# A change to a kernel

A Trainium2 kernel in raw Bass. Each change is traced through the code before it is run; then its result is given, and at the end why.

## The inputs

From the reference program:

~~~python
kernel_name = 'mk_adj_preln_d2_adj_r2_c246d4'
~~~

The reference program's inputs, by name, type and shape:

~~~text
x: float32 [32, 256, 512]
adj: float32 [256, 256]
L0_gnn_W_lang: float32 [512, 512]
L0_gnn_W_grav: float32 [512, 512]
L0_gnn_W_V: float32 [512, 512]
L0_gnn_W_O: float32 [512, 512]
L0_gnn_gate_logit: float32 []
L0_gnn_log_sigma: float32 []
L1_gnn_bias: float32 [512]
~~~

## The kernel

This version passes the check below. Parts that the changes do not touch are left out, as marked.

~~~python
from contextlib import ExitStack
import concourse.bass as bass
from concourse import mybir
F32 = mybir.dt.float32
F32R = mybir.dt.float32r
ALU = mybir.AluOpType
ACT = mybir.ActivationFunctionType
P = 128
LN_EPS = 1e-5
EPS = 1e-8
def adjacency_block(nc, x, adj, w_lang_t, w_grav_t, w_v, w_o_t, gate_logit, log_sigma, bias, out):
    B, N, D = x.shape
    DC = D // P
    NC = N // P
    GP = 2
    C = GP * NC
    PAIRS = B // GP
    assert (D, N) == (512, 256) and PAIRS % 2 == 0 and PAIRS >= 4 and DC == C == 4
    x_pairs = x.rearrange("(p g) (k r) d -> p r (g k) d", g=GP, r=P)
    out_pairs = out.rearrange("(p g) (k r) d -> p r (g k) d", g=GP, r=P)
    with ExitStack() as ctx:
        def sb(name, shape, dt=F32):
            return ctx.enter_context(nc.sbuf_tensor(name, shape, dt))
        def hi_lo(name, shape):
            return [sb(name + "_hi", shape, F32R), sb(name + "_lo", shape, F32R)]
        def sem(name):
            return ctx.enter_context(nc.semaphore(name))
        ring = [ctx.enter_context(nc.psum_tensor(f"ring{j}", [P, 512], F32)) for j in range(3)]
        rows = ctx.enter_context(nc.psum_tensor("rows", [P, GP, N], F32))
        gram_l = [ctx.enter_context(nc.psum_tensor(f"gram_l{b}", [P, NC, N], F32)) for b in range(GP)]
        gram_g = [ctx.enter_context(nc.psum_tensor(f"gram_g{b}", [P, NC, N], F32)) for b in range(GP)]
        k_turned = gram_l
        PLACES = [(name, j) for name in ("zl_lo", "zg_lo", "x1_ready", "v_lo") for j in range(4)]
        TURNS_AND_OUTPUTS = [("hT_lo", 0), ("hT_lo", 1), ("out_ready", 0), ("hT_lo", 2), ("out_ready", 1), ("hT_lo", 3),
                             ("out_ready", 2), ("out_ready", 3)]
        H_TURNED = {0: gram_l[0], 1: gram_l[1], 3: gram_l[0]}
# ... lines 37 to 50 left out
        w_lang = hi_lo("w_lang", [P, DC, D])
        w_grav = hi_lo("w_grav", [P, DC, D])
        w_vo = hi_lo("w_vo", [P, DC, D])
        x_in = [sb(f"x_in{i}", [P, C, D]) for i in range(2)]
        x1 = sb("x1", [P, C, D])
        h = sb("h", [P, C, D])
        hT = hi_lo("hT", [P, DC, C * P])
        zl_parts = sb("zl_parts", [P, 2, DC, C * P], F32R)
        zg_parts = sb("zg_parts", [P, 2, DC, C * P], F32R)
        zl = [zl_parts[:, 1], zl_parts[:, 0]]
        zg = [zg_parts[:, 1], zg_parts[:, 0]]
# ... lines 62 to 65 left out
        blocks_l = sb("blocks_l", [P, GP, 2, P])
        blocks_g = sb("blocks_g", [P, GP, 2, P])
        kT = [hi_lo(f"kT{b}", [P, NC, N]) for b in range(GP)]
        h1s = hi_lo("h1s", [P, C, D])
# ... lines 70 to 74 left out
        st0, st1 = sb("st0", [P, C, 6]), sb("st1", [P, C, 6])
        mv0, mv1 = sb("mv0", [P, C, 2]), sb("mv1", [P, C, 2])
        ve0, rs0, nm0 = col("ve0"), col("rs0"), col("nm0")
        ve1, rs1, nm1 = col("ve1"), col("rs1"), col("nm1")
        nrm2, nrm2c, rn, sq = col("nrm2"), col("nrm2c"), col("rn"), col("sq")
        rn_s = [col("rn_hi", dt=F32R), col("rn_lo", dt=F32R)]
        sq_s = [col("sq_hi", dt=F32R), col("sq_lo", dt=F32R)]
# ... lines 82 to 97 left out
        S = {n: sem(n) for n in names}
        def after(eng, name, per, p, n):
            value = per * p + n
            if isinstance(value, int) and value <= 0:
                return
            eng.wait_ge(S[name], value)
        def standing_alone(eng):
            eng.sem_inc(S["wait_carrier"], 1)
        f = lambda t: t.bitcast(F32)
        def pairs(eng, one_pair):
            one_pair(0, 0, first=True)
            with eng.Fori(0, (PAIRS - 2) // 2) as turn:
                one_pair(2 * turn + 1, 1)
                one_pair(2 * turn + 2, 0)
            one_pair(PAIRS - 1, 1, last=True)
        def ring_bank(name, j):
            if name == "hT_lo" and j in H_TURNED:
                return H_TURNED[j][:].rearrange("p k n -> p (k n)")
            return ring[place_of(name, j) % 3][:]
        flat = lambda bank: bank[:].rearrange("p k n -> p (k n)")
        LAST = {
            ("x1_ready", 0): (flat(gram_g[0]), ("y_lin", GP, PAIRS - 1, 1)),
            ("x1_ready", 1): (flat(gram_g[1]), ("y_lin", GP, PAIRS - 1, 2)),
            ("x1_ready", 2): (ring_bank("out_ready", 1), ("out_ready", C, PAIRS - 1, 2)),
            ("x1_ready", 3): (ring_bank("out_ready", 2), ("out_ready", C, PAIRS - 1, 3)),
            ("out_ready", 0): (ring_bank("out_ready", 3), ("out_ready", C, PAIRS - 1, 4)),
            ("out_ready", 1): (flat(rows), ("sqb", 1, PAIRS - 1, 1)),
            ("out_ready", 2): (flat(gram_l[0]), ("kT_lo", GP, PAIRS - 1, 1)),
            ("out_ready", 3): (flat(gram_l[1]), ("kT_lo", GP, PAIRS - 1, 2)),
        }
        def result_bank(name, j, p):
            return LAST[name, j][0] if isinstance(p, int) and p == PAIRS - 1 else ring_bank(name, j)
        block = ctx.enter_context(nc.Block())
        @block.sync
        def _(sp):
            def load(p, par, c):
                sp.dma_start(x_in[par][:, c, :], x_pairs[p][:, c, :]).then_inc(S[f"ld_x_{c}"], 16)
            for c in range(C):
                load(0, 0, c)
# ... lines 137 to 144 left out
            sp.dma_start(raw_o[:], by_rows(w_o_t)).then_inc(S["ld_wo"], 16)
            sp.wait_ge(S["c_wv_lo"], 1)
            for c in range(C):
                load(1, 1, c)
            def store(q, c):
                after(sp, "out_ready", C, q + 1, c + 1)
                sp.dma_start(out_pairs[q][:, c, :], x1[:, c, :]).then_inc(S[f"st_out_{c}"], 16)
            def one_pair(p, par, first=False, last=False):
                if not first:
                    for c in range(C):
                        if not last:
                            after(sp, "x_moved", C, p - 1, c + 1)
                            load(p + 1, 1 - par, c)
                    for c in range(C):
                        store(p - 1, c)
            pairs(sp, one_pair)
            for c in range(C):
                store(PAIRS - 1, c)
            for c in range(C):
                sp.wait_ge(S[f"st_out_{c}"], 16 + 16 * PAIRS)
        @block.tensor
        def _(pe):
            def product(dst, lhs, rhs, terms, then=None):
                todo = [(lhs(a, t), rhs(b, t)) for t in range(terms) for a, b in ((0, 0), (0, 1), (1, 0))]
                for n, (l, r) in enumerate(todo):
                    mm = pe.matmul(dst, l, r, start=(n == 0), stop=(n == len(todo) - 1))
                if then is not None:
                    mm.then_inc(S[then], 1)
# ... lines 173 to 193 left out
            def project_z(p, reader, w, done, split=None):
                for j in range(DC):
                    dst = bank(reader, j, p)
                    if split is not None:
                        pe.wait_ge(S[split], j + 1)
                    product(dst, lambda a, t: w[a][:, t, j * P:(j + 1) * P], lambda b, t: hT[b][:, t, :], DC, done)
            def project_v(p, js, first):
                for j in js:
                    dst = bank("v_lo", j, p, ("c_vo_lo", 0, 0, DC) if first and j < 3 else None)
                    product(dst, lambda a, t: hT[a][:, t, j * P:(j + 1) * P], lambda b, t: w_vo[b][:, t, :], DC, "mm_v")
# ... lines 204 to 208 left out
                    mm = pe.matmul(dst[b][:, 1, :], z[0][:, t, (c + 1) * P:(c + 2) * P],
                                   parts[:, :, t, (c + 1) * P:(c + 2) * P], start=(t == 0), stop=(t == DC - 1))
                mm.then_inc(S[done], 1)
            def mirror(p, dst, blocks, copied, done):
                for b in range(GP):
                    after(pe, copied, GP, p, b + 1)
                    pe.matmul(dst[b][:, 1, P:2 * P], blocks[:, b, 1, :], ident[:], is_transpose=True,
                              start=False, stop=True, skip_group_check=True)
                    pe.transpose(dst[b][:, 1, 0:P], blocks[:, b, 0, :], ident[:]).then_inc(S[done], 1)
            def spread(done):
                for a in range(2):
                    mm = pe.matmul(rows[:].rearrange("p a n -> p (a n)"), ones_r[:], diag[a][:].rearrange("p c r -> p (c r)"),
                                   start=(a == 0), stop=(a == 1))
                mm.then_inc(S[done], 1)
            def turn_k(q, bs=range(GP)):
                for b in bs:
                    after(pe, "k_ready", GP, q, b + 1)
                    for m in range(NC):
                        for k in range(NC):
                            mm = pe.transpose(k_turned[b][:, m, k * P:(k + 1) * P], kl[b][:, k, m * P:(m + 1) * P], ident[:])
                    mm.then_inc(S["mm_kt"], 1)
            def last_bank(name, j):
                dst, read = LAST[name, j]
                after(pe, *read)
                return dst
            def attend(p, js=range(C)):
                for j in js:
                    b, k = divmod(j, NC)
                    dst = last_bank("x1_ready", j) if isinstance(p, int) and p == PAIRS else bank("x1_ready", j, p)
                    after(pe, "kT_lo", GP, p - 1, b + 1)
                    product(dst, lambda a, t: kT[b][a][:, t, k * P:(k + 1) * P], lambda a, t: v[a][:, NC * b + t, :], NC, "mm_o")
            def convolve_chunk(p, j, prior=None):
                b, m = divmod(j, NC)
                dst = last_bank("out_ready", j) if isinstance(p, int) and p == PAIRS else bank("out_ready", j, p, prior)
                after(pe, "h1_lo", C, p - 1, NC * (b + 1))
                product(dst, lambda a, t: adj2[a][:, t, m * P:(m + 1) * P], lambda a, t: h1s[a][:, NC * b + t, :], NC, "mm_l")
            def one_pair(p, par, first=False, last=False):
                after(pe, "hT_lo", DC, p, DC)
                if first:
                    project_z(p, "zl_lo", w_lang, "mm_zl", "c_lang_lo")
# ... lines 249 to 257 left out
                    turn_k(p - 1)
                    project_z(p, "zg_lo", w_grav, "mm_zg")
                    attend(p)
                after(pe, "zl_lo", DC, p, DC)
                for b in range(GP):
                    gram(gram_l, zl, zl_parts, b, "mm_gl")
                after(pe, "zg_lo", DC, p, DC)
                for b in range(GP):
                    after(pe, "y_lin", GP, p - 1, b + 1)
                    gram(gram_g, zg, zg_parts, b, "mm_gg")
                mirror(p, gram_l, blocks_l, "blocks_l_out", "mm_fix_l")
                project_v(p, (0,), first)
                mirror(p, gram_g, blocks_g, "blocks_g_out", "mm_fix_g")
# ... lines 271 to 276 left out
                spread("mm_bcg")
                project_v(p, (3,), first)
                for name, j in TURNS_AND_OUTPUTS:
                    if name == "hT_lo" and not last:
                        turn_h_chunk(p, j)
                    if name == "out_ready" and not first:
                        convolve_chunk(p, j, ("v_lo", C, p, C - 1) if last and j == 3 else None)
            pe.wait_ge(S["c_ident"], 2)
            for j in range(C):
                turn_h_chunk(-1, j)
            pe.wait_ge(S["c_ones"], 3)
            pairs(pe, one_pair)
            for b in range(GP):
                turn_k(PAIRS - 1, (b,))
                attend(PAIRS, (NC * b, NC * b + 1))
            for j in range(C):
                convolve_chunk(PAIRS, j)
        @block.scalar
        def _(act):
            def round_hi(dst, src, done):
                act.activation(dst, src, ACT.Copy).then_inc(S[done], 1)
            def split_hi(p, made, place, dst, done, js=range(4)):
                for j in js:
                    after(act, made, 4, p, j + 1)
                    round_hi(dst[0][:, j, :], ring_bank(place, j), done)
            def normalise_h(p, par):
# ... lines 303 to 306 left out
                for c in range(C):
                    act.activation(h[:, c, :], x_in[par][:, c, :], ACT.Relu, bias=nm0[:, c:c + 1],
                                   scale=rs0[:, c:c + 1]).then_inc(S["h_ready"], 1)
            def normalise_h1(q, cs=range(C), half=0):
                after(act, "norm1", 1, q, half + 1)
                for c in cs:
                    act.activation(h1s[0][:, c, :], x1[:, c, :], ACT.Relu, bias=nm1[:, c:c + 1],
                                   scale=rs1[:, c:c + 1]).then_inc(S["h1_hi"], 1)
            def copy_blocks(p, g, blocks, made, done):
                for b in range(GP):
                    after(act, made, GP, p, b + 1)
                    act.activation(blocks[:, b].rearrange("p a n -> p (a n)"),
                                   g[b][:].rearrange("p k n -> p (k n)")[:, P:3 * P], ACT.Copy).then_inc(S[done], 1)
            def copy_sq_rows(p):
                after(act, "mm_bcg", 1, p, 1)
                act.activation(sq_b[:], rows[:], ACT.Copy).then_inc(S["sqb"], 1)
            def gauss(q, b):
                after(act, "y_dist", C, q, NC * (b + 1))
                act.activation(kg[b][:], kg[b][:], ACT.Exp, scale=scal[:, NEG_INV:NEG_INV + 1]).then_inc(S["kg_exp"], 1)
            def scale_g(q, b):
                after(act, "col_g", 3 * GP, q, 3 * (b + 1))
                for k in range(NC):
                    c = NC * b + k
                    act.activation(kg[b][:, k, :], kg[b][:, k, :], ACT.Copy, scale=fac_g[:, c:c + 1]).then_inc(S["kg_scaled"], 1)
            def kernel_hi(q, bs=range(GP)):
                for b in bs:
                    after(act, "mm_kt", GP, q, b + 1)
                    round_hi(kT[b][0][:], k_turned[b][:], "kT_hi")
            normalise_h(0, 0)
            split_hi(0, "mm_t", "hT_lo", hT, "hT_hi")
            act.wait_ge(S["ld_small"], 48)
            act.activation(scal[:, E_GATE:E_GATE + 1], scal[:, GATE:GATE + 1], ACT.Exp, scale=-1.0).then_inc(S["c_exp"], 1)
            act.activation(scal[:, SIGMA:SIGMA + 1], scal[:, LSIG:LSIG + 1], ACT.Exp).then_inc(S["c_exp"], 1)
            act.wait_ge(S["ld_grav"], 16)
            round_hi(w_grav[0][:], raw_grav[:], "c_grav_hi")
            def one_pair(p, par, first=False, last=False):
                q = p - 1
                if first:
                    split_hi(p, "mm_zl", "zl_lo", zl, "zl_hi", (0, 1))
                    act.wait_ge(S["ld_wv"], 16)
                    round_hi(wv_s[0][:], raw_v[:], "c_wv_hi")
                    split_hi(p, "mm_zl", "zl_lo", zl, "zl_hi", (2, 3))
                    act.wait_ge(S["ld_wo"], 16)
                    round_hi(wo_s[0][:], raw_o[:], "c_wo_hi")
                    split_hi(p, "mm_zg", "zg_lo", zg, "zg_hi")
                    split_hi(0, "mm_wvo", "x1_ready", w_vo, "c_vo_hi")
                    copy_blocks(p, gram_l, blocks_l, "mm_gl", "blocks_l_out")
                    copy_blocks(p, gram_g, blocks_g, "mm_gg", "blocks_g_out")
                else:
                    gauss(q, 0)
                    gauss(q, 1)
                    split_hi(p, "mm_zl", "zl_lo", zl, "zl_hi", (0,))
                    scale_g(q, 0)
                    split_hi(p, "mm_zl", "zl_lo", zl, "zl_hi", (1,))
                    scale_g(q, 1)
                    split_hi(p, "mm_zl", "zl_lo", zl, "zl_hi", (2, 3))
                    kernel_hi(q)
                    split_hi(p, "mm_zg", "zg_lo", zg, "zg_hi")
                    copy_blocks(p, gram_l, blocks_l, "mm_gl", "blocks_l_out")
                    normalise_h1(q)
                    copy_blocks(p, gram_g, blocks_g, "mm_gg", "blocks_g_out")
                split_hi(p, "mm_v", "v_lo", v, "v_hi", (0, 1))
                if not last:
                    normalise_h(p + 1, 1 - par)
                split_hi(p, "mm_v", "v_lo", v, "v_hi", (2,))
                copy_sq_rows(p)
                split_hi(p, "mm_v", "v_lo", v, "v_hi", (3,))
                if not last:
                    split_hi(p + 1, "mm_t", "hT_lo", hT, "hT_hi")
            pairs(act, one_pair)
            last_pair = PAIRS - 1
            gauss(last_pair, 0)
            gauss(last_pair, 1)
            scale_g(last_pair, 0)
            kernel_hi(last_pair, (0,))
            scale_g(last_pair, 1)
            kernel_hi(last_pair, (1,))
            for b in range(GP):
                normalise_h1(last_pair, (NC * b, NC * b + 1), half=b)
        @block.vector
        def _(dve):
            def rest_lo(dst, src, hi, done):
                dve.tensor_tensor(dst, src, f(hi), ALU.subtract).then_inc(S[done], 1)
            def split_lo(p, made, place, dst, done, js=range(4)):
                for j in js:
                    after(dve, made, 4, p, j + 1)
                    rest_lo(dst[1][:, j, :], ring_bank(place, j), dst[0][:, j, :], done)
# ... lines 394 to 396 left out
            def load_statistics(p, par, cs):
                for c in cs:
                    after(dve, f"ld_x_{c}", 16, p, 16)
                    statistics(x_in[par], st0, "stat0", (c,))
            def mean_variance(p, st, mv, made, var, cs=range(C)):
                after(dve, made, C, p, cs[-1] + 1)
                standing_alone(dve)
                for c in cs:
                    dve.bn_aggr(mv[:, c, :], st[:, c, :]).then_inc(S[var], 1)
            def shift(p, mv, rs, nm, rstd, norm, cs=range(C), half=0):
                after(dve, rstd, 2, p, 2 * half + 2)
                at = slice(cs[0], cs[-1] + 1)
                dve.scalar_tensor_tensor(out=nm[:, at], in0=mv[:, at, 0], scalar=-1.0, in1=rs[:, at],
                                         op0=ALU.mult, op1=ALU.mult).then_inc(S[norm], 1)
            def complete(p, g, blocks, made, done):
                for b in range(GP):
                    after(dve, made, GP, p, b + 1)
                    block_11 = g[b][:, 1, P:2 * P]
                    dve.tensor_tensor(block_11, block_11, blocks[:, b, 1, :], ALU.add).then_inc(S[done], 1)
# ... lines 416 to 475 left out
            def kernel_lo(q, bs=range(GP)):
                for b in bs:
                    after(dve, "kT_hi", GP, q, b + 1)
                    rest_lo(kT[b][1][:], k_turned[b][:], kT[b][0][:], "kT_lo")
            def residual(q, cs=range(C)):
                for c in cs:
                    after(dve, "mm_o", C, q, c + 1)
                    after(dve, "x_moved", C, q, c + 1)
                    dve.tensor_tensor(x1[:, c, :], x1[:, c, :], result_bank("x1_ready", c, q), ALU.add).then_inc(S["x1_ready"], 1)
                    after(dve, "x1_ready", C, q, c + 1)
                    statistics(x1, st1, "stat1", (c,))
            def affine_h1(q, cs=range(C), half=0):
                after(dve, "norm1", 1, q, half + 1)
                for c in cs:
                    dve.tensor_scalar(h[:, c, :], x1[:, c, :], rs1[:, c:c + 1], nm1[:, c:c + 1],
                                      ALU.mult, ALU.add).then_inc(S["h1_f"], 1)
            def split_h1(q, cs=range(C)):
                for c in cs:
                    after(dve, "h1_f", C, q, c + 1)
                    after(dve, "h1_hi", C, q, c + 1)
                    dve.scalar_tensor_tensor(out=h1s[1][:, c, :], in0=h[:, c, :], scalar=0.0, in1=f(h1s[0][:, c, :]),
                                             op0=ALU.max, op1=ALU.subtract).then_inc(S["h1_lo"], 1)
            def finish(q, cs=range(C)):
                for c in cs:
                    after(dve, "x1_bias", C, q, c + 1)
                    after(dve, "mm_l", C, q, c + 1)
                    dve.tensor_tensor(x1[:, c, :], x1[:, c, :], result_bank("out_ready", c, q), ALU.add).then_inc(S["out_ready"], 1)
            dve.sem_inc(S["out_ready"], C)
            for c in range(C):
# ... lines 505 to 540 left out
            for n, step in enumerate(steps):
                step().then_inc(S["c_col"], 1)
                dve.wait_ge(S["c_col"], n + 1)
            def one_pair(p, par, first=False, last=False):
                q = p - 1
                if first:
                    split_lo(p, "zl_hi", "zl_lo", zl, "zl_lo", (0, 1))
# ... lines 548 to 556 left out
                    shift(1, mv0, rs0, nm0, "rstd0", "norm0")
                    dve.wait_ge(S["c_mask"], 2)
                else:
                    distance(q, 0)
                    distance(q, 1)
                    split_lo(p, "zl_hi", "zl_lo", zl, "zl_lo", (0,))
                    sum_gauss(q, 0)
                    sum_gauss(q, 1)
                    split_lo(p, "zl_hi", "zl_lo", zl, "zl_lo", (1,))
                    mix(q, 0)
                    mix(q, 1)
                    split_lo(p, "zl_hi", "zl_lo", zl, "zl_lo", (2, 3))
                    kernel_lo(q)
                    split_lo(p, "zg_hi", "zg_lo", zg, "zg_lo", (0, 1))
                    if not last:
                        load_statistics(p + 1, 1 - par, (0, 1))
                    split_lo(p, "zg_hi", "zg_lo", zg, "zg_lo", (2,))
                    if not last:
                        load_statistics(p + 1, 1 - par, (2, 3))
                        mean_variance(p + 1, st0, mv0, "stat0", "var0")
                    split_lo(p, "zg_hi", "zg_lo", zg, "zg_lo", (3,))
                    if not last:
                        shift(p + 1, mv0, rs0, nm0, "rstd0", "norm0")
                    residual(q)
                    mean_variance(q, st1, mv1, "stat1", "var1")
                    shift(q, mv1, rs1, nm1, "rstd1", "norm1")
# ... lines 583 to 596 left out
                split_lo(p, "v_hi", "v_lo", v, "v_lo", (1,))
                factor_l(p)
                split_lo(p, "v_hi", "v_lo", v, "v_lo", (2,))
                if last:
                    distance(p, 0)
                    distance(p, 1)
                split_lo(p, "v_hi", "v_lo", v, "v_lo", (3,))
                if last:
                    sum_gauss(p, 0)
                    mix(p, 0)
                    finish(q, (0, 1))
                    sum_gauss(p, 1)
                    finish(q, (2,))
                    mix(p, 1)
                    finish(q, (3,))
                else:
                    for name, j in TURNS_AND_OUTPUTS:
                        if name == "hT_lo":
                            split_lo(p + 1, "hT_hi", "hT_lo", hT, "hT_lo", (j,))
                        elif not first:
                            finish(q, (j,))
            pairs(dve, one_pair)
            last_pair = PAIRS - 1
            kernel_lo(last_pair, (0,))
            kernel_lo(last_pair, (1,))
            half = [(0, 1), (2, 3)]
            residual(last_pair, half[0])
            mean_variance(last_pair, st1, mv1, "stat1", "var1", half[0])
            residual(last_pair, (2,))
            shift(last_pair, mv1, rs1, nm1, "rstd1", "norm1", half[0], 0)
            residual(last_pair, (3,))
            mean_variance(last_pair, st1, mv1, "stat1", "var1", half[1])
            affine_h1(last_pair, half[0], 0)
            split_h1(last_pair, half[0])
            shift(last_pair, mv1, rs1, nm1, "rstd1", "norm1", half[1], 1)
            affine_h1(last_pair, half[1], 1)
            split_h1(last_pair, half[1])
            finish(last_pair)
        @block.gpsimd
        def _(pool):
            def rstd(p, mv, ve, rs, var, done, cs=range(C), half=0):
                at = slice(cs[0], cs[-1] + 1)
                after(pool, var, C, p, cs[-1] + 1)
                standing_alone(pool)
                pool.tensor_scalar(ve[:, at], mv[:, at, 1], LN_EPS, None, ALU.add).then_inc(S[done], 1)
                after(pool, done, 2, p, 2 * half + 1)
                pool.tensor_tensor(rs[:, at], ve[:, at], neg_half[:, at], ALU.pow).then_inc(S[done], 1)
# ... lines 644 to 651 left out
                    pool.tensor_tensor(diag[a][:], ident[:].unsqueeze(1).broadcast_to([P, C, P]),
                                       f(parts[a][:]).unsqueeze(2).broadcast_to([P, C, P]), ALU.mult).then_inc(S[done], 1)
            def add_bias(q, cs=range(C)):
                for c in cs:
                    after(pool, "h1_lo", C, q, c + 1)
                    pool.tensor_tensor(x1[:, c, :], x1[:, c, :], bias_b[:], ALU.add).then_inc(S["x1_bias"], 1)
            def inverse_norms(p):
                after(pool, "dg_l", C, p, C)
                standing_alone(pool)
# ... lines 661 to 663 left out
                pool.tensor_tensor(rn[:], nrm2c[:], neg_half[:], ALU.pow).then_inc(S["rn_ready"], 1)
                after(pool, "rn_ready", 1, p, 1)
                diagonal_tiles(p, rn, rn_s, "rn_split", "diag_l", "mm_bcg", p - 1)
            def move_x(q, par):
                for c in range(C):
                    after(pool, f"st_out_{c}", 16, q, 16)
                    if c == 0:
                        after(pool, "h_ready", C, q, C)
                    standing_alone(pool)
                    pool.tensor_copy(x1[:, c, :], x_in[par][:, c, :]).then_inc(S["x_moved"], 1)
# ... lines 674 to 683 left out
            for k in range(NC):
                pool.affine_select(out=mask[:, k, :], in_=adj_raw[:, k, :], compare_op=ALU.not_equal, fill=0.0,
                                   base=k * P, pattern=[[-1, N]], channel_multiplier=1).then_inc(S["c_mask"], 1)
            def one_pair(p, par, first=False, last=False):
                q = p - 1
                if not first:
                    move_x(q, 1 - par)
                if not last:
                    rstd(p + 1, mv0, ve0, rs0, "var0", "rstd0")
                if not first:
                    rstd(q, mv1, ve1, rs1, "var1", "rstd1")
                inverse_norms(p)
                after(pool, "dg_g", C, p, C)
                diagonal_tiles(p, sq, sq_s, "sq_split", "diag_g", "mm_bcl", p)
                if not first:
                    add_bias(q)
            pairs(pool, one_pair)
            move_x(PAIRS - 1, 1)
            for b in range(GP):
                rstd(PAIRS - 1, mv1, ve1, rs1, "var1", "rstd1", (NC * b, NC * b + 1), half=b)
            add_bias(PAIRS - 1)
def kernel(**inputs):
    import numpy as _np
    import concourse.bacc as _bacc
# ... lines 708 to 721 left out
    args = [nc.dram_tensor("in_" + name, a.shape, F32, kind="ExternalInput").ap() for name, a in arrays.items()]
    out = nc.dram_tensor("out", arrays["x"].shape, F32, kind="ExternalOutput").ap()
# ... lines 724 to 727 left out
~~~

## The check

Each version is built for the chip and then run in the instruction-level simulator with its race detector on. The run must end, and the outputs must be finite and agree with the reference within bounds. A version can fail by a data race, a semaphore race, a deadlock, NaN or inf, wrong values, a read of memory that it has not written, or a refusal by the build. The simulator fills memory that was never written with NaN and refuses most reads of bytes that still belong to an earlier tile. The race detector takes semaphore waits and drains, with what follows from them, as order. Queue order serves between TensorE's matmuls and transposes, except in the row-tile case below; on another engine it does not order a compute instruction's write after an earlier compute instruction's read, whatever the distance. It also counts as data races, when nothing orders them, two engines on one PSUM bank and 32-partition quadrant, reads included; two matmuls from different row tiles of one tiling mode into one bank and quadrant; and two Pool instructions in which different Q7 cores both read or both write the same 16 partitions, the cores being counted from each operand's start partition. A wait on an engine's compute instruction covers its earlier compute instructions. Most reads of SBUF or PSUM bytes last written under another tensor's name are refused, padding included.

## Change 1, to the kernel above

~~~diff
--- before.py
+++ after.py
@@ -104,29 +104,34 @@
         def standing_alone(eng):
             eng.sem_inc(S["wait_carrier"], 1)
         f = lambda t: t.bitcast(F32)
-        def pairs(eng, one_pair):
+        def pairs(eng, one_pair, last_pair):
             one_pair(0, 0, first=True)
             with eng.Fori(0, (PAIRS - 2) // 2) as turn:
                 one_pair(2 * turn + 1, 1)
                 one_pair(2 * turn + 2, 0)
-            one_pair(PAIRS - 1, 1, last=True)
+            last_pair()
         def ring_bank(name, j):
             if name == "hT_lo" and j in H_TURNED:
                 return H_TURNED[j][:].rearrange("p k n -> p (k n)")
             return ring[place_of(name, j) % 3][:]
+        LAST = PAIRS - 1
         flat = lambda bank: bank[:].rearrange("p k n -> p (k n)")
-        LAST = {
-            ("x1_ready", 0): (flat(gram_g[0]), ("y_lin", GP, PAIRS - 1, 1)),
-            ("x1_ready", 1): (flat(gram_g[1]), ("y_lin", GP, PAIRS - 1, 2)),
-            ("x1_ready", 2): (ring_bank("out_ready", 1), ("out_ready", C, PAIRS - 1, 2)),
-            ("x1_ready", 3): (ring_bank("out_ready", 2), ("out_ready", C, PAIRS - 1, 3)),
-            ("out_ready", 0): (ring_bank("out_ready", 3), ("out_ready", C, PAIRS - 1, 4)),
-            ("out_ready", 1): (flat(rows), ("sqb", 1, PAIRS - 1, 1)),
-            ("out_ready", 2): (flat(gram_l[0]), ("kT_lo", GP, PAIRS - 1, 1)),
-            ("out_ready", 3): (flat(gram_l[1]), ("kT_lo", GP, PAIRS - 1, 2)),
+        LAST_BANKS = {
+            ("x1_ready", 0): (flat(gram_g[0]), ("y_lin", GP, LAST, 1)),
+            ("x1_ready", 1): (flat(gram_g[1]), ("y_lin", GP, LAST, 2)),
+            ("x1_ready", 2): (flat(gram_l[0]), ("kT_lo", GP, LAST, 1)),
+            ("x1_ready", 3): (flat(gram_l[1]), ("kT_lo", GP, LAST, 2)),
+            ("out_ready", 0): (flat(rows), ("sqb", 1, LAST, 1)),
+            ("out_ready", 1): (ring_bank("out_ready", 1), ("out_ready", C, LAST, 2)),
+            ("out_ready", 2): (flat(gram_g[0]), ("x1_ready", C, LAST, 1)),
+            ("out_ready", 3): (flat(gram_g[1]), ("x1_ready", C, LAST, 2)),
         }
-        def result_bank(name, j, p):
-            return LAST[name, j][0] if isinstance(p, int) and p == PAIRS - 1 else ring_bank(name, j)
+        def is_last(q):
+            return isinstance(q, int) and q == LAST
+        def result_bank(name, j, q):
+            return LAST_BANKS[name, j][0] if is_last(q) else ring_bank(name, j)
+        def x1_of(q):
+            return x_in[LAST % 2] if is_last(q) else x1
         block = ctx.enter_context(nc.Block())
         @block.sync
         def _(sp):
@@ -148,18 +153,19 @@
                 load(1, 1, c)
             def store(q, c):
                 after(sp, "out_ready", C, q + 1, c + 1)
-                sp.dma_start(out_pairs[q][:, c, :], x1[:, c, :]).then_inc(S[f"st_out_{c}"], 16)
-            def one_pair(p, par, first=False, last=False):
+                sp.dma_start(out_pairs[q][:, c, :], x1_of(q)[:, c, :]).then_inc(S[f"st_out_{c}"], 16)
+            def one_pair(p, par, first=False):
                 if not first:
                     for c in range(C):
-                        if not last:
-                            after(sp, "x_moved", C, p - 1, c + 1)
-                            load(p + 1, 1 - par, c)
+                        after(sp, "x_moved", C, p - 1, c + 1)
+                        load(p + 1, 1 - par, c)
                     for c in range(C):
                         store(p - 1, c)
-            pairs(sp, one_pair)
-            for c in range(C):
-                store(PAIRS - 1, c)
+            def last_pair():
+                for q in (LAST - 1, LAST):
+                    for c in range(C):
+                        store(q, c)
+            pairs(sp, one_pair, last_pair)
             for c in range(C):
                 sp.wait_ge(S[f"st_out_{c}"], 16 + 16 * PAIRS)
         @block.tensor
@@ -209,6 +215,17 @@
                     mm = pe.matmul(dst[b][:, 1, :], z[0][:, t, (c + 1) * P:(c + 2) * P],
                                    parts[:, :, t, (c + 1) * P:(c + 2) * P], start=(t == 0), stop=(t == DC - 1))
                 mm.then_inc(S[done], 1)
+            def grams_l(p):
+                after(pe, "zl_lo", DC, p, DC)
+                for b in range(GP):
+                    if is_last(p):
+                        after(pe, "kT_lo", GP, p - 1, b + 1)
+                    gram(gram_l, zl, zl_parts, b, "mm_gl")
+            def grams_g(p, bs=range(GP)):
+                after(pe, "zg_lo", DC, p, DC)
+                for b in bs:
+                    after(pe, "y_lin", GP, p - 1, b + 1)
+                    gram(gram_g, zg, zg_parts, b, "mm_gg")
             def mirror(p, dst, blocks, copied, done):
                 for b in range(GP):
                     after(pe, copied, GP, p, b + 1)
@@ -227,22 +244,24 @@
                         for k in range(NC):
                             mm = pe.transpose(k_turned[b][:, m, k * P:(k + 1) * P], kl[b][:, k, m * P:(m + 1) * P], ident[:])
                     mm.then_inc(S["mm_kt"], 1)
-            def last_bank(name, j):
-                dst, read = LAST[name, j]
+            def free_bank(name, j, p):
+                if not is_last(p - 1):
+                    return bank(name, j, p)
+                dst, read = LAST_BANKS[name, j]
                 after(pe, *read)
                 return dst
             def attend(p, js=range(C)):
                 for j in js:
                     b, k = divmod(j, NC)
-                    dst = last_bank("x1_ready", j) if isinstance(p, int) and p == PAIRS else bank("x1_ready", j, p)
+                    dst = free_bank("x1_ready", j, p)
                     after(pe, "kT_lo", GP, p - 1, b + 1)
                     product(dst, lambda a, t: kT[b][a][:, t, k * P:(k + 1) * P], lambda a, t: v[a][:, NC * b + t, :], NC, "mm_o")
-            def convolve_chunk(p, j, prior=None):
+            def convolve(p, j):
                 b, m = divmod(j, NC)
-                dst = last_bank("out_ready", j) if isinstance(p, int) and p == PAIRS else bank("out_ready", j, p, prior)
+                dst = free_bank("out_ready", j, p)
                 after(pe, "h1_lo", C, p - 1, NC * (b + 1))
                 product(dst, lambda a, t: adj2[a][:, t, m * P:(m + 1) * P], lambda a, t: h1s[a][:, NC * b + t, :], NC, "mm_l")
-            def one_pair(p, par, first=False, last=False):
+            def one_pair(p, par, first=False):
                 after(pe, "hT_lo", DC, p, DC)
                 if first:
                     project_z(p, "zl_lo", w_lang, "mm_zl", "c_lang_lo")
@@ -258,13 +277,8 @@
                     turn_k(p - 1)
                     project_z(p, "zg_lo", w_grav, "mm_zg")
                     attend(p)
-                after(pe, "zl_lo", DC, p, DC)
-                for b in range(GP):
-                    gram(gram_l, zl, zl_parts, b, "mm_gl")
-                after(pe, "zg_lo", DC, p, DC)
-                for b in range(GP):
-                    after(pe, "y_lin", GP, p - 1, b + 1)
-                    gram(gram_g, zg, zg_parts, b, "mm_gg")
+                grams_l(p)
+                grams_g(p)
                 mirror(p, gram_l, blocks_l, "blocks_l_out", "mm_fix_l")
                 project_v(p, (0,), first)
                 mirror(p, gram_g, blocks_g, "blocks_g_out", "mm_fix_g")
@@ -277,20 +291,43 @@
                 spread("mm_bcg")
                 project_v(p, (3,), first)
                 for name, j in TURNS_AND_OUTPUTS:
-                    if name == "hT_lo" and not last:
+                    if name == "hT_lo":
                         turn_h_chunk(p, j)
-                    if name == "out_ready" and not first:
-                        convolve_chunk(p, j, ("v_lo", C, p, C - 1) if last and j == 3 else None)
+                    elif not first:
+                        convolve(p, j)
+            def last_pair():
+                after(pe, "hT_lo", DC, LAST, DC)
+                project_z(LAST, "zl_lo", w_lang, "mm_zl")
+                turn_k(LAST - 1)
+                project_z(LAST, "zg_lo", w_grav, "mm_zg")
+                grams_l(LAST)
+                grams_g(LAST, (0,))
+                mirror(LAST, gram_l, blocks_l, "blocks_l_out", "mm_fix_l")
+                grams_g(LAST, (1,))
+                attend(LAST, (0,))
+                mirror(LAST, gram_g, blocks_g, "blocks_g_out", "mm_fix_g")
+                attend(LAST, (1, 2))
+                after(pe, "diag_l", 2, LAST, 2)
+                spread("mm_bcl")
+                attend(LAST, (3,))
+                project_v(LAST, (0,), False)
+                after(pe, "kl_sum", C, LAST, C)
+                after(pe, "diag_g", 2, LAST, 2)
+                spread("mm_bcg")
+                project_v(LAST, (1, 2, 3), False)
+                convolve(LAST, 0)
+                turn_k(LAST)
+                convolve(LAST, 1)
+                attend(PAIRS)
+                convolve(LAST, 2)
+                convolve(LAST, 3)
+                for j in range(C):
+                    convolve(PAIRS, j)
             pe.wait_ge(S["c_ident"], 2)
             for j in range(C):
                 turn_h_chunk(-1, j)
             pe.wait_ge(S["c_ones"], 3)
-            pairs(pe, one_pair)
-            for b in range(GP):
-                turn_k(PAIRS - 1, (b,))
-                attend(PAIRS, (NC * b, NC * b + 1))
-            for j in range(C):
-                convolve_chunk(PAIRS, j)
+            pairs(pe, one_pair, last_pair)
         @block.scalar
         def _(act):
             def round_hi(dst, src, done):
@@ -309,8 +346,10 @@
                                    scale=rs0[:, c:c + 1]).then_inc(S["h_ready"], 1)
             def normalise_h1(q, cs=range(C), half=0):
                 after(act, "norm1", 1, q, half + 1)
+                if is_last(q):
+                    after(act, "mm_l", C, q - 1, cs[-1] + 1)
                 for c in cs:
-                    act.activation(h1s[0][:, c, :], x1[:, c, :], ACT.Relu, bias=nm1[:, c:c + 1],
+                    act.activation(h1s[0][:, c, :], x1_of(q)[:, c, :], ACT.Relu, bias=nm1[:, c:c + 1],
                                    scale=rs1[:, c:c + 1]).then_inc(S["h1_hi"], 1)
             def copy_blocks(p, g, blocks, made, done):
                 for b in range(GP):
@@ -339,8 +378,19 @@
             act.activation(scal[:, SIGMA:SIGMA + 1], scal[:, LSIG:LSIG + 1], ACT.Exp).then_inc(S["c_exp"], 1)
             act.wait_ge(S["ld_grav"], 16)
             round_hi(w_grav[0][:], raw_grav[:], "c_grav_hi")
-            def one_pair(p, par, first=False, last=False):
+            def second_half_k(p):
                 q = p - 1
+                gauss(q, 0)
+                gauss(q, 1)
+                split_hi(p, "mm_zl", "zl_lo", zl, "zl_hi", (0,))
+                scale_g(q, 0)
+                split_hi(p, "mm_zl", "zl_lo", zl, "zl_hi", (1,))
+                scale_g(q, 1)
+                split_hi(p, "mm_zl", "zl_lo", zl, "zl_hi", (2, 3))
+                kernel_hi(q)
+                split_hi(p, "mm_zg", "zg_lo", zg, "zg_hi")
+                copy_blocks(p, gram_l, blocks_l, "mm_gl", "blocks_l_out")
+            def one_pair(p, par, first=False):
                 if first:
                     split_hi(p, "mm_zl", "zl_lo", zl, "zl_hi", (0, 1))
                     act.wait_ge(S["ld_wv"], 16)
@@ -353,36 +403,33 @@
                     copy_blocks(p, gram_l, blocks_l, "mm_gl", "blocks_l_out")
                     copy_blocks(p, gram_g, blocks_g, "mm_gg", "blocks_g_out")
                 else:
-                    gauss(q, 0)
-                    gauss(q, 1)
-                    split_hi(p, "mm_zl", "zl_lo", zl, "zl_hi", (0,))
-                    scale_g(q, 0)
-                    split_hi(p, "mm_zl", "zl_lo", zl, "zl_hi", (1,))
-                    scale_g(q, 1)
-                    split_hi(p, "mm_zl", "zl_lo", zl, "zl_hi", (2, 3))
-                    kernel_hi(q)
-                    split_hi(p, "mm_zg", "zg_lo", zg, "zg_hi")
-                    copy_blocks(p, gram_l, blocks_l, "mm_gl", "blocks_l_out")
-                    normalise_h1(q)
+                    second_half_k(p)
+                    normalise_h1(p - 1)
                     copy_blocks(p, gram_g, blocks_g, "mm_gg", "blocks_g_out")
                 split_hi(p, "mm_v", "v_lo", v, "v_hi", (0, 1))
-                if not last:
-                    normalise_h(p + 1, 1 - par)
+                normalise_h(p + 1, 1 - par)
                 split_hi(p, "mm_v", "v_lo", v, "v_hi", (2,))
                 copy_sq_rows(p)
                 split_hi(p, "mm_v", "v_lo", v, "v_hi", (3,))
-                if not last:
-                    split_hi(p + 1, "mm_t", "hT_lo", hT, "hT_hi")
-            pairs(act, one_pair)
-            last_pair = PAIRS - 1
-            gauss(last_pair, 0)
-            gauss(last_pair, 1)
-            scale_g(last_pair, 0)
-            kernel_hi(last_pair, (0,))
-            scale_g(last_pair, 1)
-            kernel_hi(last_pair, (1,))
-            for b in range(GP):
-                normalise_h1(last_pair, (NC * b, NC * b + 1), half=b)
+                split_hi(p + 1, "mm_t", "hT_lo", hT, "hT_hi")
+            def last_pair():
+                second_half_k(LAST)
+                copy_blocks(LAST, gram_g, blocks_g, "mm_gg", "blocks_g_out")
+                split_hi(LAST, "mm_v", "v_lo", v, "v_hi", (0,))
+                copy_sq_rows(LAST)
+                normalise_h1(LAST - 1, (0, 1))
+                split_hi(LAST, "mm_v", "v_lo", v, "v_hi", (1,))
+                gauss(LAST, 0)
+                gauss(LAST, 1)
+                split_hi(LAST, "mm_v", "v_lo", v, "v_hi", (2,))
+                normalise_h1(LAST - 1, (2, 3))
+                scale_g(LAST, 0)
+                scale_g(LAST, 1)
+                split_hi(LAST, "mm_v", "v_lo", v, "v_hi", (3,))
+                kernel_hi(LAST)
+                for b in range(GP):
+                    normalise_h1(LAST, (NC * b, NC * b + 1), half=b)
+            pairs(act, one_pair, last_pair)
         @block.vector
         def _(dve):
             def rest_lo(dst, src, hi, done):
@@ -478,16 +525,18 @@
                     after(dve, "kT_hi", GP, q, b + 1)
                     rest_lo(kT[b][1][:], k_turned[b][:], kT[b][0][:], "kT_lo")
             def residual(q, cs=range(C)):
+                x1 = x1_of(q)
                 for c in cs:
                     after(dve, "mm_o", C, q, c + 1)
-                    after(dve, "x_moved", C, q, c + 1)
+                    if not is_last(q):
+                        after(dve, "x_moved", C, q, c + 1)
                     dve.tensor_tensor(x1[:, c, :], x1[:, c, :], result_bank("x1_ready", c, q), ALU.add).then_inc(S["x1_ready"], 1)
                     after(dve, "x1_ready", C, q, c + 1)
                     statistics(x1, st1, "stat1", (c,))
             def affine_h1(q, cs=range(C), half=0):
                 after(dve, "norm1", 1, q, half + 1)
                 for c in cs:
-                    dve.tensor_scalar(h[:, c, :], x1[:, c, :], rs1[:, c:c + 1], nm1[:, c:c + 1],
+                    dve.tensor_scalar(h[:, c, :], x1_of(q)[:, c, :], rs1[:, c:c + 1], nm1[:, c:c + 1],
                                       ALU.mult, ALU.add).then_inc(S["h1_f"], 1)
             def split_h1(q, cs=range(C)):
                 for c in cs:
@@ -496,6 +545,7 @@
                     dve.scalar_tensor_tensor(out=h1s[1][:, c, :], in0=h[:, c, :], scalar=0.0, in1=f(h1s[0][:, c, :]),
                                              op0=ALU.max, op1=ALU.subtract).then_inc(S["h1_lo"], 1)
             def finish(q, cs=range(C)):
+                x1 = x1_of(q)
                 for c in cs:
                     after(dve, "x1_bias", C, q, c + 1)
                     after(dve, "mm_l", C, q, c + 1)
@@ -541,7 +591,19 @@
             for n, step in enumerate(steps):
                 step().then_inc(S["c_col"], 1)
                 dve.wait_ge(S["c_col"], n + 1)
-            def one_pair(p, par, first=False, last=False):
+            def second_half_k(p):
+                q = p - 1
+                distance(q, 0)
+                distance(q, 1)
+                split_lo(p, "zl_hi", "zl_lo", zl, "zl_lo", (0,))
+                sum_gauss(q, 0)
+                sum_gauss(q, 1)
+                split_lo(p, "zl_hi", "zl_lo", zl, "zl_lo", (1,))
+                mix(q, 0)
+                mix(q, 1)
+                split_lo(p, "zl_hi", "zl_lo", zl, "zl_lo", (2, 3))
+                kernel_lo(q)
+            def one_pair(p, par, first=False):
                 q = p - 1
                 if first:
                     split_lo(p, "zl_hi", "zl_lo", zl, "zl_lo", (0, 1))
@@ -557,26 +619,14 @@
                     shift(1, mv0, rs0, nm0, "rstd0", "norm0")
                     dve.wait_ge(S["c_mask"], 2)
                 else:
-                    distance(q, 0)
-                    distance(q, 1)
-                    split_lo(p, "zl_hi", "zl_lo", zl, "zl_lo", (0,))
-                    sum_gauss(q, 0)
-                    sum_gauss(q, 1)
-                    split_lo(p, "zl_hi", "zl_lo", zl, "zl_lo", (1,))
-                    mix(q, 0)
-                    mix(q, 1)
-                    split_lo(p, "zl_hi", "zl_lo", zl, "zl_lo", (2, 3))
-                    kernel_lo(q)
+                    second_half_k(p)
                     split_lo(p, "zg_hi", "zg_lo", zg, "zg_lo", (0, 1))
-                    if not last:
-                        load_statistics(p + 1, 1 - par, (0, 1))
+                    load_statistics(p + 1, 1 - par, (0, 1))
                     split_lo(p, "zg_hi", "zg_lo", zg, "zg_lo", (2,))
-                    if not last:
-                        load_statistics(p + 1, 1 - par, (2, 3))
-                        mean_variance(p + 1, st0, mv0, "stat0", "var0")
+                    load_statistics(p + 1, 1 - par, (2, 3))
+                    mean_variance(p + 1, st0, mv0, "stat0", "var0")
                     split_lo(p, "zg_hi", "zg_lo", zg, "zg_lo", (3,))
-                    if not last:
-                        shift(p + 1, mv0, rs0, nm0, "rstd0", "norm0")
+                    shift(p + 1, mv0, rs0, nm0, "rstd0", "norm0")
                     residual(q)
                     mean_variance(q, st1, mv1, "stat1", "var1")
                     shift(q, mv1, rs1, nm1, "rstd1", "norm1")
@@ -597,41 +647,59 @@
                 split_lo(p, "v_hi", "v_lo", v, "v_lo", (1,))
                 factor_l(p)
                 split_lo(p, "v_hi", "v_lo", v, "v_lo", (2,))
-                if last:
-                    distance(p, 0)
-                    distance(p, 1)
                 split_lo(p, "v_hi", "v_lo", v, "v_lo", (3,))
-                if last:
-                    sum_gauss(p, 0)
-                    mix(p, 0)
-                    finish(q, (0, 1))
-                    sum_gauss(p, 1)
-                    finish(q, (2,))
-                    mix(p, 1)
-                    finish(q, (3,))
-                else:
-                    for name, j in TURNS_AND_OUTPUTS:
-                        if name == "hT_lo":
-                            split_lo(p + 1, "hT_hi", "hT_lo", hT, "hT_lo", (j,))
-                        elif not first:
-                            finish(q, (j,))
-            pairs(dve, one_pair)
-            last_pair = PAIRS - 1
-            kernel_lo(last_pair, (0,))
-            kernel_lo(last_pair, (1,))
-            half = [(0, 1), (2, 3)]
-            residual(last_pair, half[0])
-            mean_variance(last_pair, st1, mv1, "stat1", "var1", half[0])
-            residual(last_pair, (2,))
-            shift(last_pair, mv1, rs1, nm1, "rstd1", "norm1", half[0], 0)
-            residual(last_pair, (3,))
-            mean_variance(last_pair, st1, mv1, "stat1", "var1", half[1])
-            affine_h1(last_pair, half[0], 0)
-            split_h1(last_pair, half[0])
-            shift(last_pair, mv1, rs1, nm1, "rstd1", "norm1", half[1], 1)
-            affine_h1(last_pair, half[1], 1)
-            split_h1(last_pair, half[1])
-            finish(last_pair)
+                for name, j in TURNS_AND_OUTPUTS:
+                    if name == "hT_lo":
+                        split_lo(p + 1, "hT_hi", "hT_lo", hT, "hT_lo", (j,))
+                    elif not first:
+                        finish(q, (j,))
+            def last_pair():
+                before = LAST - 1
+                v_lo = lambda j: split_lo(LAST, "v_hi", "v_lo", v, "v_lo", (j,))
+                second_half_k(LAST)
+                split_lo(LAST, "zg_hi", "zg_lo", zg, "zg_lo")
+                complete(LAST, gram_l, blocks_l, "mm_fix_l", "fixed_l")
+                diagonals(LAST, 0, gram_l, nrm2, "fixed_l", "dg_l")
+                for b in range(GP):
+                    mask_cosine(LAST, b)
+                residual(before, (0,))
+                complete(LAST, gram_g, blocks_g, "mm_fix_g", "fixed_g")
+                diagonals(LAST, 1, gram_g, sq, "fixed_g", "dg_g")
+                residual(before, (1, 2))
+                sum_cosine(LAST)
+                residual(before, (3,))
+                mean_variance(before, st1, mv1, "stat1", "var1")
+                factor_l(LAST)
+                v_lo(0)
+                shift(before, mv1, rs1, nm1, "rstd1", "norm1")
+                distance(LAST, 0)
+                distance(LAST, 1)
+                v_lo(1)
+                sum_gauss(LAST, 0)
+                sum_gauss(LAST, 1)
+                affine_h1(before)
+                v_lo(2)
+                mix(LAST, 0)
+                mix(LAST, 1)
+                split_h1(before, (0, 1))
+                v_lo(3)
+                kernel_lo(LAST)
+                split_h1(before, (2, 3))
+                finish(before, (0, 1))
+                residual(LAST, (0, 1))
+                mean_variance(LAST, st1, mv1, "stat1", "var1", (0, 1))
+                residual(LAST, (2,))
+                shift(LAST, mv1, rs1, nm1, "rstd1", "norm1", (0, 1), 0)
+                residual(LAST, (3,))
+                mean_variance(LAST, st1, mv1, "stat1", "var1", (2, 3))
+                affine_h1(LAST, (0, 1), 0)
+                split_h1(LAST, (0, 1))
+                finish(before, (2, 3))
+                shift(LAST, mv1, rs1, nm1, "rstd1", "norm1", (2, 3), 1)
+                affine_h1(LAST, (2, 3), 1)
+                split_h1(LAST, (2, 3))
+                finish(LAST)
+            pairs(dve, one_pair, last_pair)
         @block.gpsimd
         def _(pool):
             def rstd(p, mv, ve, rs, var, done, cs=range(C), half=0):
@@ -652,6 +720,7 @@
                     pool.tensor_tensor(diag[a][:], ident[:].unsqueeze(1).broadcast_to([P, C, P]),
                                        f(parts[a][:]).unsqueeze(2).broadcast_to([P, C, P]), ALU.mult).then_inc(S[done], 1)
             def add_bias(q, cs=range(C)):
+                x1 = x1_of(q)
                 for c in cs:
                     after(pool, "h1_lo", C, q, c + 1)
                     pool.tensor_tensor(x1[:, c, :], x1[:, c, :], bias_b[:], ALU.add).then_inc(S["x1_bias"], 1)
@@ -664,6 +733,9 @@
                 pool.tensor_tensor(rn[:], nrm2c[:], neg_half[:], ALU.pow).then_inc(S["rn_ready"], 1)
                 after(pool, "rn_ready", 1, p, 1)
                 diagonal_tiles(p, rn, rn_s, "rn_split", "diag_l", "mm_bcg", p - 1)
+            def square_norms(p):
+                after(pool, "dg_g", C, p, C)
+                diagonal_tiles(p, sq, sq_s, "sq_split", "diag_g", "mm_bcl", p)
             def move_x(q, par):
                 for c in range(C):
                     after(pool, f"st_out_{c}", 16, q, 16)
@@ -684,24 +756,28 @@
             for k in range(NC):
                 pool.affine_select(out=mask[:, k, :], in_=adj_raw[:, k, :], compare_op=ALU.not_equal, fill=0.0,
                                    base=k * P, pattern=[[-1, N]], channel_multiplier=1).then_inc(S["c_mask"], 1)
-            def one_pair(p, par, first=False, last=False):
+            def one_pair(p, par, first=False):
                 q = p - 1
                 if not first:
                     move_x(q, 1 - par)
-                if not last:
-                    rstd(p + 1, mv0, ve0, rs0, "var0", "rstd0")
+                rstd(p + 1, mv0, ve0, rs0, "var0", "rstd0")
                 if not first:
                     rstd(q, mv1, ve1, rs1, "var1", "rstd1")
                 inverse_norms(p)
-                after(pool, "dg_g", C, p, C)
-                diagonal_tiles(p, sq, sq_s, "sq_split", "diag_g", "mm_bcl", p)
+                square_norms(p)
                 if not first:
                     add_bias(q)
-            pairs(pool, one_pair)
-            move_x(PAIRS - 1, 1)
-            for b in range(GP):
-                rstd(PAIRS - 1, mv1, ve1, rs1, "var1", "rstd1", (NC * b, NC * b + 1), half=b)
-            add_bias(PAIRS - 1)
+            def last_pair():
+                before = LAST - 1
+                move_x(before, 0)
+                inverse_norms(LAST)
+                square_norms(LAST)
+                rstd(before, mv1, ve1, rs1, "var1", "rstd1")
+                add_bias(before)
+                for b in range(GP):
+                    rstd(LAST, mv1, ve1, rs1, "var1", "rstd1", (NC * b, NC * b + 1), half=b)
+                add_bias(LAST)
+            pairs(pool, one_pair, last_pair)
 def kernel(**inputs):
     import numpy as _np
     import concourse.bacc as _bacc
~~~

### Trace

1. The hunks, in order.
   - `pairs` takes a `last_pair` callable. `LAST` becomes an integer and `LAST_BANKS` replaces the old table. `x1_of(q)` gives `x_in[LAST % 2]` for the last pair.
   - SP: stores read `x1_of(q)`; the last two pairs are stored in `last_pair`.
   - PE: `grams_l` and `grams_g` are factored out. `free_bank` replaces `last_bank`. `convolve` replaces `convolve_chunk` and loses the `prior` argument. `last_pair` has its own order.
   - ACT: `normalise_h1` gains an `mm_l` wait for the last pair; `second_half_k` and `last_pair` are added.
   - DVE: `residual`, `affine_h1` and `finish` use `x1_of`; `last_pair` interleaves the pairs `before` and `LAST`.
   - Pool: `square_norms` is factored out; `last_pair` drops `move_x(PAIRS - 1, 1)`.

2. `x1_of`. Take PAIRS = 4, so LAST = 3 and its input sits in `x_in[1]`. Does a later load overwrite it? The last SP load is in `one_pair(2, 0)`, `load(3, 1, c)`, and `last_pair` loads nothing. Are the bytes ready before `residual(3)` on DVE? `load_statistics(3, 1, ...)` in pair 2 waits on `ld_x_{c}` on DVE itself. Could ACT still be reading `x_in[1]` in `normalise_h(3, 1)`? `residual(3)` waits `mm_o`, whose PE producer follows `hT_lo` of pair 3, which needs the transposes of `h`, so those reads have ended. Closed.

3. Stores. `store(3, c)` waits `out_ready` at 4*4 + c+1. DVE starts with `dve.sem_inc(S["out_ready"], C)` and adds four per pair, so the count after `finish(3, c)` is 4 + 12 + c+1 = 16 + c+1. They agree. The final wait of 16 + 16*PAIRS matches one store per pair plus an initial 16, which is also what `move_x` counts on.

4. Reuse of `rs1`, `nm1`, `h` and `h1s` in the last pair. Pool's `rstd(LAST, half 0)` waits `var1` of LAST, which DVE issues after `split_h1(before, (2, 3))`; that waited `h1_hi` for all four chunks, so ACT's reads of `rs1` and `nm1` are over. `h1s[0]` is guarded by `after(act, "mm_l", C, q - 1, cs[-1] + 1)`: 8+2 = 10 for half 0, 12 for half 1. `affine_h1(3)` overwrites `h` chunks 0 and 1 after `finish(before, (0, 1))` waited `x1_bias`, which Pool gives after `h1_lo`. Each is ordered by a semaphore.

5. Gram and `rows` banks. `turn_k(LAST)` writes `gram_l` after `k_ready` of LAST. `attend(PAIRS)` uses `gram_g` after `y_lin`, then `gram_l` after `kT_lo` 2*3+1 and 2*3+2. `convolve(PAIRS, 0)` takes `rows` after `sqb`; 2 and 3 take `gram_g` after `x1_ready` of LAST 1 and 2, the reads that `residual(LAST, (0, 1))` makes. These waits name the actual readers.

6. Cross-engine order in the middle of `last_pair`. PE's `attend(LAST, (0,))` feeds DVE's `residual(before, (0,))`; the gram_g mirror precedes DVE's `complete` of `gram_g`; attend 1 and 2 precede `spread("mm_bcl")`, and DVE takes `residual(before, (1, 2))` before `sum_cosine`. Attend 3 can reuse a bank whose chunk 0 DVE has already read. Then `kl_sum` opens `spread("mm_bcg")`. ACT's v chunks, `gauss` and `scale_g` alternate with DVE's `v_lo`, `sum_gauss` and `mix` without a visible cycle. The internals of `sum_cosine`, `distance`, `mix` and `sum_gauss` are left out.

7. Ring banks of the convolutions. `ring_bank` gives `ring[place_of(name, j) % 3]`, except that hT chunks 0, 1 and 3 live in `gram_l` through `H_TURNED`. The code of `place_of` and `bank` is left out, but the order can be followed: `PLACES` holds zl, zg, x1, v as places 0 to 15. From `TURNS_AND_OUTPUTS`, without the hT chunks held elsewhere, come out 0, hT 2, out 1, out 2, out 3: places 16 to 20, 21 in all, a multiple of three.
   - out 0: place 16, ring 1, previous user v 1.
   - hT 2: place 17, ring 2, previous user v 2.
   - out 1: place 18, ring 0, previous user v 3.
   - out 2: place 19, ring 1, previous user out 0.
   - out 3: place 20, ring 2, previous user hT 2, of pair p+1.

   The old table fits: it used the banks of out 1, 2 and 3 as three distinct ones.

8. What does `convolve(LAST, 3)` wait for? The old line was `convolve_chunk(p, j, ("v_lo", C, p, C - 1) if last and j == 3 else None)`. It named v chunk 2 (count C-1 = 3), exactly the previous user of ring 2 when hT 2 is not turned. So for `last` and j == 3 alone the default of `bank` was replaced. The new line is `dst = free_bank("out_ready", j, p)`, and for p = LAST, `is_last(p - 1)` is false, so it runs `return bank(name, j, p)` with no prior. No hunk alters `bank`.

9. Can the default be met? In a middle pair p the previous user is hT 2 of pair p+1, read by DVE in `split_lo(p + 1, "hT_hi", "hT_lo", ...)`, so the count that frees it is 4*(p+1)+3. For p = 2: 15, reached within pair 2. For p = 3: 19. `hT_lo` has no visible initial increment: `after(pe, "hT_lo", DC, p, DC)` at p = 0 wants 4. Increments come four per pair, for pairs 0 to 3: 16 in all. DVE's `last_pair` has no hT split, PE's no `turn_h_chunk`. A wait for 19 never passes.

10. Consequence. PE stops before `mm_l` of `before` chunk 3. DVE's `finish(before, (2, 3))` then waits for that count for ever, ACT's `normalise_h1(LAST, ..., half=1)` waits for `mm_l` 12, and SP's stores wait on `out_ready`. The remaining convolutions never issue.

11. Weighing. Data hazards of the new interleaving close through steps 2 to 5. The dropped `prior` leaves PE waiting, on every schedule, on an hT read that the last pair no longer makes. The reservation is that the body of `bank` is left out; the old explicit override, matched by the place arithmetic, is the evidence for its default. The forecast is a deadlock in the last pair.

Verdict before the run: it deadlocks (chance of passing: 14 in 100).

### Result

The version deadlocked.

~~~text
DeadlockException: Deadlock detected!
simulate(): machine quiescent with 11 timeline(s) still parked — deadlock:
  The program has branches, so an instruction said to be still to come may never run.
  Core 0: PE is stuck at I-1671 (EventSemaphore, just before kernel.py:176): hT_lo (Sem143) is 64 and must be >= 67. Everything found on this core that adds to it has run; DVE I-2729 (TensorTensor, kernel.py:436) is the last in program order.
  Core 0: SP is stuck at I-218 (DMACopy, kernel.py:156): out_ready (Sem196) is 63 and must be >= 64. DVE I-2980 (TensorTensor, kernel.py:552) would add 1, but DVE is stuck at it; 4 more instructions would add to it.
  Core 0: DVE is stuck at I-2980 (TensorTensor, kernel.py:552): mm_l (Sem195) is 59 and must be >= 60. PE I-1677 (Matmult, kernel.py:176) would add 1, but comes 6 instructions after I-1671, where PE is stuck; 4 more instructions would add to it.
  Core 0: PL is stuck at I-3304 (TensorTensor, kernel.py:726): h1_lo (Sem193) is 62 and must be >= 63. DVE I-2988 (TensorScalarPtr, kernel.py:545) would add 1
~~~

## Trying a fix

Steps 8 and 9 found this. With the message's counts PAIRS is 16, and `convolve(LAST, 3)` waits for `hT_lo` 4*16+3 = 67 where 64 is final. `mm_l` 59 of 60 and `out_ready` 63 of 64 follow. The `v_lo` prior must return for this call alone.

~~~diff
--- before.py
+++ after.py
@@ -245,7 +245,7 @@
                             mm = pe.transpose(k_turned[b][:, m, k * P:(k + 1) * P], kl[b][:, k, m * P:(m + 1) * P], ident[:])
                     mm.then_inc(S["mm_kt"], 1)
-            def free_bank(name, j, p):
+            def free_bank(name, j, p, prior=None):
                 if not is_last(p - 1):
-                    return bank(name, j, p)
+                    return bank(name, j, p, prior)
                 dst, read = LAST_BANKS[name, j]
                 after(pe, *read)
@@ -257,7 +257,7 @@
                     after(pe, "kT_lo", GP, p - 1, b + 1)
                     product(dst, lambda a, t: kT[b][a][:, t, k * P:(k + 1) * P], lambda a, t: v[a][:, NC * b + t, :], NC, "mm_o")
-            def convolve(p, j):
+            def convolve(p, j, prior=None):
                 b, m = divmod(j, NC)
-                dst = free_bank("out_ready", j, p)
+                dst = free_bank("out_ready", j, p, prior)
                 after(pe, "h1_lo", C, p - 1, NC * (b + 1))
                 product(dst, lambda a, t: adj2[a][:, t, m * P:(m + 1) * P], lambda a, t: h1s[a][:, NC * b + t, :], NC, "mm_l")
@@ -321,5 +321,5 @@
                 attend(PAIRS)
                 convolve(LAST, 2)
-                convolve(LAST, 3)
+                convolve(LAST, 3, ("v_lo", C, LAST, C - 1))
                 for j in range(C):
                     convolve(PAIRS, j)
~~~

The wait becomes `v_lo` 4*15+3 = 63, given by `v_lo(2)` on DVE well before `kernel_lo(LAST)`, so PE reaches the remaining convolutions and `finish(before, (2, 3))` gets its `mm_l` 60. Ring 2 then holds no unread data. All other calls keep their default. The tail after this point has not run yet: the second half of `h1s` and the `LAST_BANKS` of the last convolutions could hide a race, though their printed waits name the readers. Chance of passing: 88 in 100.

The patched version passed the check.

The pass confirms the restored prior: `convolve(LAST, 3)` no longer waits on a turn that never comes, and the last convolutions showed no race or deadlock in the simulator; the patched version was not run on a chip. The patch cures the fault, adds no order beyond the real reader of the bank, and gives up no part of the new interleaving. Its account of ring 2 rests on the left-out `place_of` and `bank`.

## Why change 1 failed

A wait above the total of all increments never passes; the rule comes from the code and the message. Before the change, `("v_lo", C, p, C - 1) if last and j == 3 else None` protected these lines by naming the last real user of the bank. A chip would hang likewise; the Trainium skill's page on debugging hangs lists unsatisfiable semaphore waits as a cause.

The trace in hindsight. The forecast of a deadlock was right, and by the real cause. Steps 8 and 9 decided it. One detail is false. Step 10 has `normalise_h1(LAST, ..., half=1)` waiting for `mm_l` 12; its first line waits on `norm1`, and the `shift` that raises it stands after `finish(before, (2, 3))` on DVE, so ACT stops at `norm1` (3 + 2 = 5 for four pairs). Steps 7 to 9 inferred `place_of` and the default of `bank`, both left out; the message settles the default. Step 6 left bodies unseen; the patched version shows no cycle there in the simulator.

To carry over. When a refactor of a pipelined loop's last trip drops an argument that overrode a default wait, work out the default's value for that trip and compare it with the total of increments the program ever makes.
